# A change to a kernel

A Trainium2 kernel in Tile for eight cores. Each change is traced through the code before it is run; then its result is given, and at the end why.

## The inputs

From the reference program:

~~~python
kernel_name = 'mk_xattn_ffn_d2_seqx_r4_18616d'
~~~

The reference program's inputs, by name, type and shape, before any split over the cores:

~~~text
x: bfloat16 [32, 100, 256]
ctx_1024: bfloat16 [32, 361, 256]
L0_xattn_Wq: bfloat16 [256, 256]
L0_xattn_bq: bfloat16 [256]
L0_xattn_Wkv: bfloat16 [256, 512]
L0_xattn_bkv: bfloat16 [512]
L0_ffn_centroids: bfloat16 [8, 256]
L0_ffn_ln_g: bfloat16 [8, 256]
L0_ffn_ln_b: bfloat16 [8, 256]
L0_ffn_w1: bfloat16 [8, 1024, 256]
L0_ffn_b1: bfloat16 [8, 1024]
L0_ffn_w2: bfloat16 [8, 256, 1024]
L0_ffn_b2: bfloat16 [8, 256]
L1_xattn_Wq: bfloat16 [256, 256]
L1_xattn_bq: bfloat16 [256]
L1_xattn_Wk: bfloat16 [256, 256]
L1_xattn_bk: bfloat16 [256]
L1_xattn_Wv: bfloat16 [256, 256]
L1_xattn_bv: bfloat16 [256]
L1_xattn_Wo: bfloat16 [256, 256]
L1_xattn_bo: bfloat16 [256]
L1_xattn_g0: bfloat16 [256]
L1_xattn_b0: bfloat16 [256]
L1_xattn_g1: bfloat16 [256]
L1_xattn_b1: bfloat16 [256]
L1_ffn_Wg: bfloat16 [8, 256]
L1_ffn_W1: bfloat16 [8, 1024, 256]
L1_ffn_b1: bfloat16 [8, 1024]
L1_ffn_Wo: bfloat16 [256, 512]
L1_ffn_bo: bfloat16 [256]
~~~

## The kernel

This version passes the check below. Parts that the changes do not touch are left out, as marked.

~~~python
import concourse.bass as bass
import concourse.tile as tile
from concourse import mybir
F32 = mybir.dt.float32
BF = mybir.dt.bfloat16
ACT = mybir.ActivationFunctionType
ALU = mybir.AluOpType
AX = mybir.AxisListType
EPS = 1e-5
NB, LQ, LK, D = 4, 100, 361, 256
T = NB * LQ
LP = 368
KT = [(0, 120), (120, 120), (240, 121)]
GROUPS = [list(range(8))]
C0, C1 = 64, 128
def input_shard_spec():
    ax = ("core_a", "core_b", "hbm")
    return {
        "x": (ax, None, None),
        "ctx_1024": (ax, None, None),
        "L0_ffn_w1": (ax, None, None),
        "L0_ffn_w2": (ax, None, None),
        "L0_ffn_b1": (ax, None),
        "L0_ffn_ln_g": (ax, None),
        "L0_ffn_ln_b": (ax, None),
        "L1_ffn_W1": (ax, None, None),
        "L1_ffn_b1": (ax, None),
    }
def interleave(*gens):
    st = [[g, 0.0, float(c)] for g, c in gens]
    while st:
        s = min(st, key=lambda s: s[1] / s[2])
        try:
            s[1] += next(s[0]) or 1.0
        except StopIteration:
            st.remove(s)
def chain(*gens):
    for g in gens:
        yield from g
def kernel(tc: tile.TileContext, ins: dict, outs: list) -> None:
    nc = tc.nc
    ins = {k: v[tuple(slice(None) for _ in v.shape)] for k, v in ins.items()}
    from contextlib import ExitStack
    with ExitStack() as es:
        es.enter_context(nc.allow_low_precision(reason="bf16 matmul operands"))
        cp = es.enter_context(tc.sbuf_pool(name="const", bufs=1))
        wp = es.enter_context(tc.sbuf_pool(name="work", bufs=1))
        ps_sc = es.enter_context(tc.psum_pool(name="ps_sc", bufs=2))
        ps_av = es.enter_context(tc.psum_pool(name="ps_av", bufs=1))
        ps_h = es.enter_context(tc.psum_pool(name="ps_h", bufs=2))
        ps_yt = es.enter_context(tc.psum_pool(name="ps_yt", bufs=1))
        ps_mm = es.enter_context(tc.psum_pool(name="ps_mm", bufs=2))
        setup_es = ExitStack()
        sp = setup_es.enter_context(tc.sbuf_pool(name="setup", bufs=1))
        def sc_tile(shape, dt=F32):
            return ps_sc.tile(shape, dt, tag="sc", name="sc")
        def av_tile(shape, dt=F32):
            return ps_av.tile(shape, dt, tag="av", name="av")
        def h_tile(shape, dt=F32):
            return ps_h.tile(shape, dt, tag="h", name="h")
        def yt_tile(shape, dt=F32):
            return ps_yt.tile(shape, dt, tag="yt", name="yt")
        banks = {"mm": ps_mm, "h": ps_h, "yt": ps_yt, "sc": ps_sc, "av": ps_av}
        rot = {"list": ["mm", "h", "sc", "yt", "mm", "h", "sc", "av"], "i": 0}
        def mm_tile(shape, dt=F32):
            tag = rot["list"][rot["i"] % len(rot["list"])]
            rot["i"] += 1
            return banks[tag].tile(shape, dt, tag=tag, name=tag)
        def mmul(out, lhsT, rhs, start, stop, **kw):
            nc.tensor.matmul(out, lhsT=lhsT, rhs=rhs, start=start, stop=stop, **kw)
        V, A, G = nc.vector, nc.scalar, nc.gpsimd
        def cpy(eng, out, in_):
            if eng is A:
                A.copy(out=out, in_=in_)
            else:
                eng.tensor_copy(out=out, in_=in_)
        ident = cp.tile([128, 128], BF, name="ident")
# ... lines 78 to 80 left out
        neghalf = cp.tile([128, 2], F32, name="neghalf")
        G.memset(neghalf[:], -0.5)
        ident32 = cp.tile([128, 128], F32, name="ident32")
        V.tensor_copy(out=ident32[:], in_=ident[:])
        x_sb = sp.tile([100, NB, D], BF, name="x_sb")
        ws = cp.tile([128, 8, 2056], BF, name="ws", tag="w3A")
# ... lines 87 to 94 left out
        ctx_sb = sp.tile([128, NB, 3, D], BF, name="ctx_sb")
        def load_ctx(b):
            nc.sync.dma_start(
                out=ctx_sb[:120, b, :, :],
                in_=ins["ctx_1024"][b, 0:360, :].rearrange("(j p) d -> p j d", p=120))
        st1 = sp.tile([32, 128], BF, name="st1")
        V.memset(st1[:], 0.0)
        def rows(ap):
            return ap.flatten().rearrange("(r c) -> r c", c=128)
        A.dma_start(out=st1[2:4, :], in_=rows(ins["L0_ffn_ln_g"]))
        A.dma_start(out=st1[4:6, :], in_=rows(ins["L0_ffn_ln_b"]))
        A.dma_start(out=st1[6:14, :], in_=rows(ins["L0_ffn_b1"]))
        A.dma_start(out=st1[0:2, :], in_=rows(ins["L0_xattn_bq"]))
# ... lines 108 to 112 left out
        wq0 = sp.tile([128, 2, 256], BF, name="wq0")
        A.dma_start(out=wq0[:], in_=ins["L0_xattn_Wq"].rearrange("(k p) n -> p k n", p=128))
        wkv0 = sp.tile([128, 2, 512], BF, name="wkv0")
        A.dma_start(out=wkv0[:], in_=ins["L0_xattn_Wkv"].rearrange("(k p) n -> p k n", p=128))
        nc.sync.dma_start(out=w2n, in_=ins["L0_ffn_w2"].rearrange("o (k p) f -> p (o k) f", p=128))
        A.dma_start(out=st1[14:16, :], in_=rows(ins["L1_xattn_bq"]))
        A.dma_start(out=st1[16:24, :], in_=rows(ins["L1_ffn_b1"]))
        warm = cp.tile([128, 2], F32, name="warm")
        A.activation(out=warm[:], in_=neghalf[:], func=ACT.Exp)
# ... lines 122 to 124 left out
        def bcast(name, ap, n, pool=cp, eng=G):
            t = pool.tile([128, n], BF, name=name)
            eng.dma_start(out=t[:], in_=ap.flatten().rearrange("(o n) -> o n", o=1).broadcast_to([128, n]))
            return t
        bv0bc = bcast("bv0bc", ins["L0_xattn_bkv"][256:512], 256, sp, nc.sync)
        nat = sp.tile([128, 2, 1536], BF, name="nat")
# ... lines 131 to 136 left out
        cen = sp.tile([16, 256], BF, name="cen")
        G.dma_start(out=cen[0:8, :], in_=ins["L0_ffn_centroids"])
        G.dma_start(out=cen[8:16, :], in_=ins["L1_ffn_Wg"])
        b2p = cp.tile([128, 4, 256], BF, name="b2p")
# ... lines 141 to 152 left out
        m16 = cp.tile([128, 8], BF, name="m16")
# ... lines 154 to 158 left out
        m32 = cp.tile([128, 4], BF, name="m32")
# ... lines 160 to 164 left out
        m16x = sp.tile([128, 8, 200], BF, name="m16x")
        V.tensor_copy(out=m16x[:], in_=m16[:].unsqueeze(2).broadcast_to([128, 8, 200]))
        ones_bf = cp.tile([128, 128], BF, name="ones_bf")
        V.memset(ones_bf[:], 1.0)
        NEX = 8
        exs = [cp.tile([128, 428], BF, name="ex%d" % i) for i in range(NEX)]
        for t in exs:
            V.memset(t[:, 400:428], 0.0)
        ctxT = cp.tile([128, 2, NB * LP], BF, name="ctxT")
        V.memset(ctxT[:].rearrange("p k (b c) -> p k b c", c=LP)[:, :, :, LK:LP], 0.0)
        kT0 = cp.tile([128, 2, NB * LP], BF, name="kT0")
        V.memset(kT0[:].rearrange("p k (b c) -> p k b c", c=LP)[:, :, :, LK:LP], 0.0)
        kT1 = cp.tile([128, 2, NB * LP], BF, name="kT1")
        v1 = cp.tile([128, NB, 3, 8, 33], BF, name="v1")
        V.memset(kT1[:].rearrange("p k (b c) -> p k b c", c=LP)[:, :, :, LK:LP], 0.0)
        V.memset(v1[:, :, :, :, 32:33], 1.0)
        v0 = cp.tile([128, NB, 3, 16, 17], BF, name="v0")
        G.memset(v0[:, :, :, :, 16:17], 1.0)
        utri = cp.tile([128, 128], BF, name="utri")
        ex_n = [0]
        def next_ex():
            ex_n[0] += 1
            return exs[ex_n[0] % NEX]
        def ln_stats(src, name):
            st = wp.tile([100, 2, 6], F32, name=name + "_st", tag="st", bufs=3)
            mv = wp.tile([100, 2, 2], F32, name=name + "_mv", tag="mv", bufs=4)
            rs = wp.tile([100, 2], F32, name=name + "_rs", tag="rs", bufs=4)
            te = wp.tile([100, 2], F32, name=name + "_te", tag="te", bufs=4)
            for j in range(2):
                V.bn_stats(out=st[:, j, :], in_=src[:, j, :])
            for j in range(2):
                V.bn_aggr(out=mv[:, j, :], in_=st[:, j, :])
            G.tensor_scalar(out=te[:], in0=mv[:, :, 1], scalar1=EPS, scalar2=None, op0=ALU.add)
            G.tensor_tensor(out=rs[:], in0=te[:], in1=neghalf[:100, :], op=ALU.pow)
            return mv, rs, te
        def ln_apply(src, dst, mv, rs):
            for j in range(2):
                V.tensor_scalar(out=dst[:, j, :], in0=src[:, j, :], scalar1=mv[:, j, 0:1],
                                scalar2=rs[:, j:j + 1], op0=ALU.subtract, op1=ALU.mult)
        def to_cT(src, name, eng):
            dst = wp.tile([128, 2, 228], BF, name=name, tag="cT", bufs=2)
            G.memset(dst[:, :, 200:228], 0.0)
            p = mm_tile([128, 2, 200], BF)
            for k in range(2):
                for j in range(2):
                    nc.tensor.transpose(p[:, k, j * 100:(j + 1) * 100], src[:, j, k * 128:(k + 1) * 128],
                                        ident[:100, :100])
            cpy(eng, dst[:, :, 0:200], p[:])
            return dst
        def to_cT32(src, name, eng):
            dst = wp.tile([128, 2, 200], F32, name=name, tag="cT32", bufs=1)
            p = mm_tile([128, 2, 200], F32)
            for k in range(2):
                for j in range(2):
                    nc.tensor.transpose(p[:, k, j * 100:(j + 1) * 100], src[:, j, k * 128:(k + 1) * 128],
                                        ident32[:100, :100])
            cpy(eng, dst[:], p[:])
            return dst
        def act_t(name, h, dt=F32):
            return wp.tile([100, 2, D], dt, name="%s_%d" % (name, h), tag="%s_%d" % (name, h), bufs=1)
        x1, y0, y0T = [None, None], [None, None], [None, None]
        def ln0(h):
            xs = x_sb[:, 2 * h:2 * h + 2, :]
            mv, rs, _ = ln_stats(xs, "ln0")
            y0[h] = act_t("yb", h, BF)
            ln_apply(xs, y0[h], mv, rs)
        def add_bv0(h):
            x1[h] = act_t("xa", h)
            G.tensor_tensor(out=x1[h][:], in0=x_sb[:, 2 * h:2 * h + 2, :],
                            in1=bv0bc[:100, :].unsqueeze(1).broadcast_to([100, 2, D]), op=ALU.add)
        def ctx_tr(b, eng):
            for k in range(2):
                p = mm_tile([128, LK + 7], BF)
                for j, (o, n) in enumerate(KT):
                    nc.tensor.transpose(p[:, o:o + n], ctx_sb[:n, b, j, k * 128:(k + 1) * 128], ident[:n, :n])
                cpy(eng[k], ctxT[:, k, b * LP:b * LP + LK], p[:, :LK])
                yield 0.3
        def kproj(kT, w, off, b, eng):
            for m in range(2):
                p = mm_tile([128, LK])
                for k in range(2):
                    mmul(p[:], w[:, k, off + m * 128:off + (m + 1) * 128], ctxT[:, k, b * LP:b * LP + LK],
                         k == 0, k == 1)
                cpy(eng[m], kT[:, m, b * LP:b * LP + LK], p[:])
                yield 0.35
        def vproj(v, w, off, hd, b, eng):
            for j, (o, n) in enumerate(KT):
                p = mm_tile([128, 256])
                for k in range(2):
                    mmul(p[:], ctxT[:, k, b * LP + o:b * LP + o + 128], w[:, k, off:off + 256], k == 0, k == 1)
                cpy(eng[j], v[:n, b, j, :, 0:hd], p[:n, :].rearrange("p (h d) -> p h d", d=hd))
                yield 0.25
        def qproj0(h):
            y0T[h] = to_cT(y0[h], "y0T", V)
            out = []
            for m in range(2):
# ... lines 261 to 263 left out
                qT = wp.tile([128, 200], BF, name="qT", tag="qT", bufs=2)
                A.activation(out=qT[:], in_=p[:], func=ACT.Identity, bias=vecT[:, m:m + 1])
                q = wp.tile([128, 8, 200], BF, name="qbd", tag="qbd", bufs=3)
# ... lines 267 to 270 left out
        def att0(h, qbd):
            pend = []
            def av_part(av, m, g, ex):
                for i in range(4):
                    hh = m * 8 + g * 4 + i
                    for j, (o, n) in enumerate(KT):
                        mmul(av[:, hh, :], ex[j][:n, i * 100:i * 100 + 128], v0[:n, b, j, hh, :], j == 0, j == 2)
            for bb in range(2):
                b = 2 * h + bb
                av = av_tile([128, 16, 17])
                pend = None
                for m in range(2):
                    for g in range(2):
                        ex = []
                        for j, (o, n) in enumerate(KT):
                            p = sc_tile([128, 4, 100])
                            mmul(p[:], kT0[:, m, b * LP + o:b * LP + o + 128],
                                 qbd[m][:, g * 4:(g + 1) * 4, bb * 100:(bb + 1) * 100], True, True)
                            e = next_ex()
                            A.activation(out=e[:n, 0:400], in_=p[:n, :, :].rearrange("p h q -> p (h q)"),
                                         func=ACT.Exp, scale=0.25)
                            ex.append(e)
                            if j == 1 and pend is not None:
                                av_part(*pend)
                                pend = None
                            yield 0.3
                        pend = (av, m, g, ex)
                av_part(*pend)
                rc = wp.tile([100, 16], F32, name="rc0", tag="rc0", bufs=2)
                V.reciprocal(out=rc[:], in_=av[:100, :, 16])
                tmp = wp.tile([100, 16, 16], F32, name="tmp0", tag="tmp0", bufs=1)
                V.tensor_tensor(out=tmp[:], in0=av[:100, :, 0:16],
                                in1=rc[:].unsqueeze(2).broadcast_to([100, 16, 16]), op=ALU.mult)
                V.tensor_tensor(out=x1[h][:, bb, :], in0=x1[h][:, bb, :], in1=tmp[:].rearrange("p h d -> p (h d)"),
                                op=ALU.add)
                yield 0.3
        w1A = cp.tile([128, 8, 2056], BF, name="w1A")
        w2A = cp.tile([128, 8, 2048], BF, name="w2A")
        w3D = nc.dram_tensor("w3D", [128, 8, 2056], BF)[:, :, :]
        l1T = {nm: cp.tile([128, 2, 256], BF, name="t_" + nm) for nm in ("Wq", "Wk", "Wv", "Wo")}
        woT = cp.tile([128, 4, 256], BF, name="woT")
        cenT = cp.tile([128, 2, 16], F32, name="cenT")
        qvb = cp.tile([128, 256], F32, name="qvb")
        vecT = cp.tile([128, 24], F32, name="vecT")
        lnb = cp.tile([128, 2], BF, name="lnb")
        cc_es = ExitStack()
        cc = cc_es.enter_context(tc.collective(replica_groups=GROUPS, shared_outs=[w1A[:], w2A[:], w3D], sems=3))
        incs = []
        def bc(dst, src):
            incs.append(cc.remote_dma_broadcast_einops(dst, src, remote_sem=cc.sems[len(incs)],
                                                       repeat="R p f -> S p R f"))
        pool_es = ExitStack()
        pool_es.enter_context(tc.manual_schedule(engines={mybir.EngineType.Pool}))
        ln0(0)
        p = mm_tile([128, 32], BF)
        nc.tensor.transpose(p[:], st1[:32, :], ident[:32, :32])
        V.tensor_copy(out=vecT[:], in_=p[:, 0:24])
        V.tensor_copy(out=lnb[:], in_=vecT[:, 4:6])
        for k in range(2):
# ... lines 330 to 339 left out
        V.tensor_tensor(out=w1T[:, 2048:2056], in0=p[:], in1=vecT[:, 6:14], op=ALU.add)
        bc(w1A[:], w1T)
        for b in range(2):
            for _ in ctx_tr(b, (A, V)):
                pass
        qbd = [qproj0(0), None]
        for b in range(2):
            for _ in kproj(kT0, wkv0, 0, b, (A, V)):
                pass
            for _ in vproj(v0, wkv0, 256, 16, b, (A, V, A)):
                pass
            if b == 0:
                for h in range(2):
# ... lines 353 to 363 left out
        def setup2():
# ... lines 365 to 372 left out
            for i, dst in enumerate((w1A[:], w2A[:], w3D)):
                cc.wait_inc(cc.sems[i], incs[i], acquire=[dst])
            cc_es.close()
            for b in (2, 3):
                yield from ctx_tr(b, (V, V))
            qbd[1] = qproj0(1)
            yield 0.7
            for b in (2, 3):
# ... lines 381 to 403 left out
            V.tensor_tensor(out=qvb[:], in0=bq1bc[:], in1=bv1bc[:], op=ALU.add)
        interleave((att0(0, qbd[0]), 8.0), (setup2(), 13.0))
        rot.update(list=["mm"], i=0)
        setup_es.close()
        lp = es.enter_context(tc.sbuf_pool(name="late", bufs=1))
        w3A = cp.tile([128, 8, 2056], BF, name="w3A", tag="w3A")
        for e in range(8):
            nc.sync.dma_start(out=w3A[:, e, :], in_=w3D[:, e, :])
        PT0 = [lp.tile([128, 8, 228], BF, name="PT")]
        G.memset(PT0[0][:, :, 200:228], 0.0)
        m32x = lp.tile([128, 4, 200], BF, name="m32x")
        G.tensor_copy(out=m32x[:], in_=m32[:].unsqueeze(2).broadcast_to([128, 4, 200]))
        iota2 = lp.tile([128, C0, 2], BF, name="iota2")
        iota1 = lp.tile([128, 128, 8], BF, name="iota1")
        G.iota(iota1[:], pattern=[[1, 128], [0, 8]], base=1, channel_multiplier=0, allow_small_or_imprecise_dtypes=True)
        G.iota(iota2[:], pattern=[[1, C0], [0, 2]], base=1, channel_multiplier=0, allow_small_or_imprecise_dtypes=True)
        x2 = [None, None]
        def rank(oh):
            rk = mm_tile([128, 2, 8])
            mmul(rk[:, 0, :], utri[:100, :], oh[:, 0, :], True, True)
            mmul(rk[:, 1, :], utri[:100, :], oh[:, 1, :], True, False)
            mmul(rk[:, 1, :], ones_bf[:100, :], oh[:, 0, :], False, True)
            return rk
        def logits(src, col):
            p = mm_tile([128, 2, 8])
            for j in range(2):
                for k in range(2):
                    mmul(p[:100, j, :], src[:, k, j * 100:(j + 1) * 100], cenT[:, k, col:col + 8], k == 0, k == 1)
            return p
        def small(shape, dt, name, bufs=2):
            return wp.tile(shape, dt, name=name, tag=name, bufs=bufs)
        def ffn0(h):
            mv, rs, te = ln_stats(x1[h], "ln1")
            y1 = act_t("yf", h)
            ln_apply(x1[h], y1, mv, rs)
            r2 = small([100, 2], F32, "r2")
            G.tensor_tensor(out=r2[:], in0=mv[:, :, 1], in1=rs[:], op=ALU.mult)
            G.tensor_tensor(out=r2[:], in0=r2[:], in1=rs[:], op=ALU.mult)
            G.tensor_scalar(out=r2[:], in0=r2[:], scalar1=EPS, scalar2=None, op0=ALU.add)
            G.tensor_tensor(out=r2[:], in0=r2[:], in1=neghalf[:100, :], op=ALU.pow)
            yield 0.5
            yT = to_cT32(y1, "y1T", V)
            yield 0.5
            lg = logits(yT, 0)
            mx = small([100, 2], F32, "mx")
            V.tensor_reduce(out=mx[:], in_=lg[:100, :, :], axis=AX.X, op=ALU.max)
            oh = small([100, 2, 8], BF, "oh")
            V.tensor_tensor(out=oh[:], in0=lg[:100, :, :], in1=mx[:].unsqueeze(2).broadcast_to([100, 2, 8]),
                            op=ALU.is_equal)
            gate = small([100, 2], F32, "gate")
            A.activation(out=gate[:], in_=mx[:], func=ACT.Tanh, scale=0.5)
            yield 0.3
            rk = rank(oh)
            rm = small([100, 2, 8], BF, "rm")
            V.tensor_tensor(out=rm[:], in0=rk[:100, :, :], in1=oh[:], op=ALU.mult)
            P = lp.tile([100, 2, 4, C0, 2], BF, name="P0", tag="P")
            for j in range(2):
                V.tensor_tensor(out=P[:, j], in0=iota2[:100].unsqueeze(1).broadcast_to([100, 4, C0, 2]),
                                in1=rm[:, j, :].rearrange("p (r e) -> p r e", e=2).unsqueeze(2).broadcast_to([100, 4, C0, 2]),
                                op=ALU.is_equal)
            xh = act_t("yb", h, BF)
            for j in range(2):
                V.tensor_scalar(out=xh[:, j, :], in0=y1[:, j, :], scalar1=r2[:, j:j + 1], scalar2=None, op0=ALU.mult)
            V.tensor_scalar(out=gate[:], in0=gate[:], scalar1=0.5, scalar2=0.5, op0=ALU.mult, op1=ALU.add)
            G.tensor_tensor(out=x1[h][:], in0=x1[h][:], in1=y1[:], op=ALU.add)
            yield 0.3
            xg = lp.tile([128, 2, 8 * C0], BF, name="xg0", tag="xg")
            for m in range(2):
                p = mm_tile([128, 8 * C0])
                for j in range(2):
                    mmul(p[:], xh[:, j, m * 128:(m + 1) * 128], P[:, j].rearrange("p r c e -> p (r c e)"),
                         j == 0, j == 1)
                cpy((A, V)[m], xg[:, m, :].rearrange("p (r e c) -> p r c e", e=2, r=4),
                    p[:].rearrange("p (r c e) -> p r c e", e=2, r=4))
                yield 0.5
            p = mm_tile([128, 4, 200], BF)
            for pr in range(4):
                for j in range(2):
                    nc.tensor.transpose(p[:, pr, j * 100:(j + 1) * 100],
                                        P[:, j, pr].rearrange("p c e -> p (c e)"),
                                        ident[:100, :100])
            PT = PT0[0]
            V.tensor_copy(out=PT[:, 0:4, 0:200], in_=p[:])
            yield 0.4
            y2 = lp.tile([128, 4, 256], BF, name="y2", tag="z")
            hq = []
            def stage2(e, hT, yt):
                for m in range(2):
                    for fb in range(8):
                        mmul(yt[:, m, e % 4, :], w2A[:, e, fb * 256 + m * 128:fb * 256 + (m + 1) * 128],
                             hT[:, fb, :], fb == 0, fb == 7)
            def close4(q, yt):
                ys = lp.tile([128, 2, 2, C0, 2], BF, name="ys", tag="ys", bufs=2)
                for m in range(2):
                    cpy((A, V)[m], ys[:, m], yt[:, m].rearrange("p (r e) c -> p r c e", e=2))
                pt = mm_tile([128, 2, 256], BF)
                for pr in range(2):
                    for m in range(2):
                        nc.tensor.transpose(pt[:, pr, m * 128:(m + 1) * 128],
                                            ys[:, m, pr].rearrange("p c e -> p (c e)"), ident[:])
                V.tensor_tensor(out=y2[:, 2 * q:2 * q + 2, :], in0=pt[:], in1=b2p[:, 2 * q:2 * q + 2, :], op=ALU.add)
            prev = None
            yt = None
            for e in range(8):
                hp = h_tile([128, 8, C0])
                mmul(hp[:], ident[:], w1A[:, e, 2048:2056].unsqueeze(2).broadcast_to([128, 8, C0]), True, False,
                     skip_group_check=True)
                for fb in range(8):
                    for k in range(2):
                        mmul(hp[:, fb, :], w1A[:, e, k * 1024 + fb * 128:k * 1024 + (fb + 1) * 128],
                             xg[:, k, e * C0:(e + 1) * C0], False, fb == 7 and k == 1, skip_group_check=True)
                hT = lp.tile([128, 8, C0], BF, name="hT", tag="hT", bufs=3)
                if e % 2:
                    A.activation(out=hT[:], in_=hp[:], func=ACT.Relu)
                else:
                    V.tensor_scalar(out=hT[:], in0=hp[:], scalar1=0.0, scalar2=None, op0=ALU.max)
                yield 0.7
                if prev is not None:
                    if prev[0] % 4 == 0:
                        yt = yt_tile([128, 2, 4, C0])
                    stage2(prev[0], prev[1], yt)
                    yield 0.5
                    if prev[0] == 3:
                        close4(0, yt)
                        yield 0.4
                prev = (e, hT)
            stage2(7, prev[1], yt)
            close4(1, yt)
            yield 0.6
            x2[h] = act_t("xb", h)
            for j in range(2):
                p = mm_tile([128, 256])
                for pr in range(4):
                    mmul(p[:], PT[:, pr, j * 100:j * 100 + 128], y2[:, pr, :], pr == 0, pr == 3)
                V.scalar_tensor_tensor(out=x2[h][:, j, :], in0=p[:100, :], scalar=gate[:, j:j + 1],
                                       in1=x1[h][:, j, :], op0=ALU.mult, op1=ALU.add)
                yield 0.4
        def kv1(b, eng):
            yield from kproj(kT1, l1T["Wk"], 0, b, eng[0:2])
            yield from vproj(v1, l1T["Wv"], 0, 32, b, eng)
        x3, y3 = [None, None], [None, None]
        def att1(h):
            mv, rs, _ = ln_stats(x2[h], "ln2")
            yq = act_t("yb", h, BF)
            ln_apply(x2[h], yq, mv, rs)
            yield 0.5
            yqT = to_cT(yq, "yqT", V)
            yield 0.3
            qb = wp.tile([128, 2, 4, 200], BF, name="qbd1", tag="qbd", bufs=3)
            for m in range(2):
                p = mm_tile([128, 200])
                for k in range(2):
                    mmul(p[:], l1T["Wq"][:, k, m * 128:(m + 1) * 128], yqT[:, k, 0:200], k == 0, k == 1)
                qT = wp.tile([128, 200], BF, name="qT", tag="qT", bufs=2)
                A.activation(out=qT[:], in_=p[:], func=ACT.Identity, bias=vecT[:, 14 + m:15 + m])
                V.tensor_tensor(out=qb[:, m, :, :], in0=qT[:].unsqueeze(1).broadcast_to([128, 4, 200]),
                                in1=m32x[:], op=ALU.mult)
                yield 0.4
            O = act_t("xa", h)
            for j in range(2):
                p = mm_tile([128, 256])
                for k in range(2):
                    mmul(p[:], yqT[:, k, j * 100:j * 100 + 128], l1T["Wq"][:, k, :], k == 0, k == 1)
                V.tensor_tensor(out=O[:, j, :], in0=p[:100, :], in1=qvb[:100, :], op=ALU.add)
                yield 0.3
            for bb in range(2):
                b = 2 * h + bb
                av = av_tile([128, 8, 33])
                pend = None
                def av_part(m, ex):
                    for i in range(4):
                        hh = m * 4 + i
                        for j, (o, n) in enumerate(KT):
                            mmul(av[:, hh, :], ex[j][:n, i * 100:i * 100 + 128], v1[:n, b, j, hh, :], j == 0, j == 2)
                for m in range(2):
                    ex = []
                    for j, (o, n) in enumerate(KT):
                        p = sc_tile([128, 4, 100])
                        mmul(p[:], kT1[:, m, b * LP + o:b * LP + o + 128], qb[:, m, :, bb * 100:(bb + 1) * 100],
                             True, True)
                        e = next_ex()
                        A.activation(out=e[:n, 0:400], in_=p[:n, :, :].rearrange("p h q -> p (h q)"),
                                     func=ACT.Exp, scale=0.0625)
                        ex.append(e)
                        if j == 1 and pend is not None:
                            av_part(*pend)
                            pend = None
                        yield 0.35
                    pend = (m, ex)
                av_part(*pend)
                rc = small([100, 8], F32, "rc1")
                V.reciprocal(out=rc[:], in_=av[:100, :, 32])
                tmp = wp.tile([100, 8, 32], F32, name="tmp1", tag="tmp0", bufs=1)
                V.tensor_tensor(out=tmp[:], in0=av[:100, :, 0:32],
                                in1=rc[:].unsqueeze(2).broadcast_to([100, 8, 32]), op=ALU.mult)
                V.tensor_tensor(out=O[:, bb, :], in0=O[:, bb, :], in1=tmp[:].rearrange("p h d -> p (h d)"), op=ALU.add)
                yield 0.4
            def bc2(t):
                return t[:100, :].unsqueeze(1).broadcast_to([100, 2, D])
            mv, rs, _ = ln_stats(O, "ln3")
            On = act_t("yf", h)
            ln_apply(O, On, mv, rs)
            V.tensor_tensor(out=On[:], in0=On[:], in1=bc2(g0bc), op=ALU.mult)
            V.tensor_tensor(out=On[:], in0=On[:], in1=bc2(b0bc), op=ALU.add)
            Ob = act_t("yb", h, BF)
            A.copy(out=Ob[:], in_=On[:])
            yield 0.5
            OT = to_cT(Ob, "OT", V)
            yield 0.5
            O2 = act_t("xa", h)
            for j in range(2):
                p = mm_tile([128, 256])
                for k in range(2):
                    mmul(p[:], OT[:, k, j * 100:j * 100 + 128], l1T["Wo"][:, k, :], k == 0, k == 1)
                tmp = wp.tile([100, 256], F32, name="tmp2", tag="tmp0", bufs=1)
                V.tensor_tensor(out=tmp[:], in0=p[:100, :], in1=bo1bc[:100, :], op=ALU.add)
                V.scalar_tensor_tensor(out=O2[:, j, :], in0=tmp[:], scalar=0.0, in1=On[:, j, :],
                                       op0=ALU.max, op1=ALU.add)
                yield 0.4
            mv, rs, _ = ln_stats(O2, "ln4")
            x3[h] = act_t("yf", h)
            ln_apply(O2, x3[h], mv, rs)
            V.tensor_tensor(out=x3[h][:], in0=x3[h][:], in1=bc2(g1bc), op=ALU.mult)
            G.tensor_tensor(out=x2[h][:], in0=x2[h][:], in1=bc2(b1bc), op=ALU.add)
            V.tensor_tensor(out=x3[h][:], in0=x3[h][:], in1=x2[h][:], op=ALU.add)
            yield 0.4
        ob = cp.tile([100, NB, D], BF, name="ob")
        def ffn1(h):
            mv, rs, _ = ln_stats(x3[h], "ln5")
            y3 = act_t("xb", h)
            ln_apply(x3[h], y3, mv, rs)
            y3b = act_t("yb", h, BF)
            A.copy(out=y3b[:], in_=y3[:])
            yield 0.5
            yT = to_cT32(y3, "y3T", V)
            yield 0.5
            gl = logits(yT, 8)
            m8 = small([100, 2, 8], F32, "m8")
            for j in range(2):
                V.max(out=m8[:, j, :], in_=gl[:100, j, :])
            mk = small([100, 2, 8], BF, "mk")
            V.tensor_tensor(out=mk[:], in0=gl[:100, :, :], in1=m8[:, :, 1:2].broadcast_to([100, 2, 8]), op=ALU.is_ge)
            ee = small([100, 2, 8], F32, "ee")
            V.tensor_tensor(out=ee[:], in0=gl[:100, :, :], in1=m8[:, :, 0:1].broadcast_to([100, 2, 8]),
                            op=ALU.subtract)
            yield 0.2
            rk = rank(mk)
            A.activation(out=ee[:], in_=ee[:], func=ACT.Exp)
            rm = small([100, 2, 8], BF, "rm")
            V.tensor_tensor(out=rm[:], in0=rk[:100, :, :], in1=mk[:], op=ALU.mult)
            P = lp.tile([100, 2, C1, 8], BF, name="P1", tag="P")
            for j in range(2):
                V.tensor_tensor(out=P[:, j], in0=iota1[:100, 0:C1, :],
                                in1=rm[:, j, :].unsqueeze(1).broadcast_to([100, C1, 8]), op=ALU.is_equal)
            yield 0.2
            xg = lp.tile([128, 2, 8 * C1], BF, name="xg1", tag="xg")
            for nb in range(2):
                for m in range(2):
                    p = mm_tile([128, 512])
                    for j in range(2):
                        mmul(p[:], y3b[:, j, m * 128:(m + 1) * 128],
                             P[:, j, 64 * nb:64 * nb + 64, :].rearrange("p c e -> p (c e)"), j == 0, j == 1)
                    cpy((A, V)[m], xg[:, m, :].rearrange("p (e c) -> p c e", e=8)[:, 64 * nb:64 * nb + 64, :],
                        p[:].rearrange("p (c e) -> p c e", e=8))
                    yield 0.5
            ss = small([100, 2], F32, "ss")
            V.tensor_reduce(out=ss[:], in_=ee[:], axis=AX.X, op=ALU.add)
            G.tensor_tensor(out=ee[:], in0=ee[:], in1=mk[:], op=ALU.mult)
            s2 = small([100, 2], F32, "s2")
            V.tensor_reduce(out=s2[:], in_=ee[:], axis=AX.X, op=ALU.add)
            den = small([100, 2], F32, "den")
            V.scalar_tensor_tensor(out=den[:], in0=ss[:], scalar=1e-9, in1=s2[:], op0=ALU.mult, op1=ALU.add)
            V.reciprocal(out=den[:], in_=den[:])
            cs = small([100, 2], F32, "cs")
            V.tensor_tensor(out=cs[:], in0=s2[:], in1=den[:], op=ALU.mult)
            comb = small([100, 2, 8], BF, "comb")
            V.tensor_tensor(out=comb[:], in0=ee[:], in1=den[:].unsqueeze(2).broadcast_to([100, 2, 8]), op=ALU.mult)
            for j in range(2):
                V.tensor_tensor(out=P[:, j], in0=P[:, j], in1=comb[:, j, :].unsqueeze(1).broadcast_to([100, C1, 8]),
                                op=ALU.mult)
            yield 0.1
            for j in range(2):
                V.scalar_tensor_tensor(out=x3[h][:, j, :], in0=bofbc[:100, :], scalar=cs[:, j:j + 1],
                                       in1=x3[h][:, j, :], op0=ALU.mult, op1=ALU.add)
            z = lp.tile([128, 8, 256], BF, name="z", tag="z")
            PT = PT0[0]
            zt = [None]
            def stage2(e, g):
                if e % 2 == 0:
                    zt[0] = yt_tile([128, 2, 256])
                for hb in range(4):
                    mmul(zt[0][:, e % 2, :], g[:, hb, :], woT[:, hb, :], hb == 0, hb == 3)
                if e % 2 == 1:
                    cpy(A, z[:, e - 1:e + 1, :], zt[0][:])
            prev = None
            for e in range(8):
                sg = lp.tile([128, 4, C1], BF, name="sg", tag="sg", bufs=2)
                g = lp.tile([128, 4, C1], BF, name="g", tag="hT", bufs=3)
                for half in (1, 0):
                    hp = h_tile([128, 4, C1])
                    mmul(hp[:], ident[:], w3A[:, e, 2048 + 4 * half:2052 + 4 * half].unsqueeze(2).broadcast_to([128, 4, C1]),
                         True, False, skip_group_check=True)
                    for fb in range(4):
                        f = half * 4 + fb
                        for k in range(2):
                            mmul(hp[:, fb, :], w3A[:, e, k * 1024 + f * 128:k * 1024 + (f + 1) * 128],
                                 xg[:, k, e * C1:(e + 1) * C1], False, fb == 3 and k == 1, skip_group_check=True)
                    if half:
                        A.activation(out=sg[:], in_=hp[:], func=ACT.Tanh, scale=0.5)
                    else:
                        V.scalar_tensor_tensor(out=g[:], in0=sg[:], scalar=1.0, in1=hp[:], op0=ALU.add, op1=ALU.mult)
                    yield 0.7
                if e in (1, 2):
                    q = e - 1
                    p = mm_tile([128, 4, 200], BF)
                    for i in range(4):
                        for j in range(2):
                            nc.tensor.transpose(p[:, i, j * 100:(j + 1) * 100], P[:, j, :, 4 * q + i], ident[:100, :100])
                    V.tensor_copy(out=PT[:, 4 * q:4 * q + 4, 0:200], in_=p[:])
                    yield 0.4
                if prev is not None:
                    stage2(*prev)
                    yield 0.5
                prev = (e, g)
            stage2(*prev)
            yield 0.5
            for j in range(2):
                p = mm_tile([128, 256])
                for e in range(8):
                    mmul(p[:], PT[:, e, j * 100:j * 100 + 128], z[:, e, :], e == 0, e == 7)
                V.tensor_tensor(out=ob[:, 2 * h + j, :], in0=p[:100, :], in1=x3[h][:, j, :], op=ALU.add)
                yield 0.9
        interleave((att0(1, qbd[1]), 8.0), (ffn0(0), 15.0))
        interleave((ffn0(1), 15.0), (chain(kv1(0, (V, A, V)), kv1(1, (V, A, V)), att1(0)), 14.0))
        oD = nc.dram_tensor("oD", [100, 8, NB * D], BF)[:, :, :]
        out_es = ExitStack()
        cc = out_es.enter_context(tc.collective(replica_groups=GROUPS, shared_outs=[oD], sems=1))
        interleave((chain(kv1(2, (V, A, V)), kv1(3, (V, A, V)), att1(1)), 14.0), (ffn1(0), 19.0))
        for _ in ffn1(1):
            pass
        inc = cc.remote_dma_broadcast_einops(oD, ob[:].rearrange("p b d -> p (b d)"),
                                             remote_sem=cc.sems[0], repeat="R p f -> S p R f")
        cc.wait_inc(cc.sems[0], inc, acquire=[oD])
        out_es.close()
        for r in range(8):
            eng = nc.sync if r % 2 else nc.scalar
            eng.dma_start(out=outs[0][r * 4:(r + 1) * 4, :, :].rearrange("b q d -> q b d"),
                          in_=oD[:, r, :].rearrange("p (b d) -> p b d", b=NB))
        pool_es.close()
~~~

## The check

Each version is built for the chip and then run in the instruction-level simulator with its race detector on. The run must end, and the outputs must be finite and agree with the reference within bounds. A version can fail by a data race, a semaphore race, a deadlock, NaN or inf, wrong values, a read of memory that it has not written, or a refusal by the build. The simulator fills memory that was never written with NaN and refuses most reads of bytes that still belong to an earlier tile. Tile gives a tile its slot at its first write; tiles of one tag take their slots in the order in which the code first writes them, while other ready work may be reordered; a deadlock over slots is found when the kernel is built.

## Change 1, to the kernel above

~~~diff
--- before.py
+++ after.py
@@ -26,6 +26,14 @@
         "L1_ffn_W1": (ax, None, None),
         "L1_ffn_b1": (ax, None),
     }
+def timeline(*gens):
+    st = [[g, float(t0)] for g, t0 in gens]
+    while st:
+        s = min(st, key=lambda s: s[1])
+        try:
+            s[1] += next(s[0]) or 1.0
+        except StopIteration:
+            st.remove(s)
 def interleave(*gens):
     st = [[g, 0.0, float(c)] for g, c in gens]
     while st:
@@ -293,7 +301,7 @@
                             if j == 1 and pend is not None:
                                 av_part(*pend)
                                 pend = None
-                            yield 0.3
+                            yield 0.42
                         pend = (av, m, g, ex)
                 av_part(*pend)
                 rc = wp.tile([100, 16], F32, name="rc0", tag="rc0", bufs=2)
@@ -303,7 +311,7 @@
                                 in1=rc[:].unsqueeze(2).broadcast_to([100, 16, 16]), op=ALU.mult)
                 V.tensor_tensor(out=x1[h][:, bb, :], in0=x1[h][:, bb, :], in1=tmp[:].rearrange("p h d -> p (h d)"),
                                 op=ALU.add)
-                yield 0.3
+                yield 0.8
         w1A = cp.tile([128, 8, 2056], BF, name="w1A")
         w2A = cp.tile([128, 8, 2048], BF, name="w2A")
         w3D = nc.dram_tensor("w3D", [128, 8, 2056], BF)[:, :, :]
@@ -441,9 +449,9 @@
             G.tensor_tensor(out=r2[:], in0=r2[:], in1=rs[:], op=ALU.mult)
             G.tensor_scalar(out=r2[:], in0=r2[:], scalar1=EPS, scalar2=None, op0=ALU.add)
             G.tensor_tensor(out=r2[:], in0=r2[:], in1=neghalf[:100, :], op=ALU.pow)
-            yield 0.5
+            yield 2.5
             yT = to_cT32(y1, "y1T", V)
-            yield 0.5
+            yield 1.2
             lg = logits(yT, 0)
             mx = small([100, 2], F32, "mx")
             V.tensor_reduce(out=mx[:], in_=lg[:100, :, :], axis=AX.X, op=ALU.max)
@@ -452,7 +460,7 @@
                             op=ALU.is_equal)
             gate = small([100, 2], F32, "gate")
             A.activation(out=gate[:], in_=mx[:], func=ACT.Tanh, scale=0.5)
-            yield 0.3
+            yield 1.0
             rk = rank(oh)
             rm = small([100, 2, 8], BF, "rm")
             V.tensor_tensor(out=rm[:], in0=rk[:100, :, :], in1=oh[:], op=ALU.mult)
@@ -466,7 +474,7 @@
                 V.tensor_scalar(out=xh[:, j, :], in0=y1[:, j, :], scalar1=r2[:, j:j + 1], scalar2=None, op0=ALU.mult)
             V.tensor_scalar(out=gate[:], in0=gate[:], scalar1=0.5, scalar2=0.5, op0=ALU.mult, op1=ALU.add)
             G.tensor_tensor(out=x1[h][:], in0=x1[h][:], in1=y1[:], op=ALU.add)
-            yield 0.3
+            yield 1.8
             xg = lp.tile([128, 2, 8 * C0], BF, name="xg0", tag="xg")
             for m in range(2):
                 p = mm_tile([128, 8 * C0])
@@ -475,7 +483,7 @@
                          j == 0, j == 1)
                 cpy((A, V)[m], xg[:, m, :].rearrange("p (r e c) -> p r c e", e=2, r=4),
                     p[:].rearrange("p (r c e) -> p r c e", e=2, r=4))
-                yield 0.5
+                yield 0.7
             p = mm_tile([128, 4, 200], BF)
             for pr in range(4):
                 for j in range(2):
@@ -484,7 +492,7 @@
                                         ident[:100, :100])
             PT = PT0[0]
             V.tensor_copy(out=PT[:, 0:4, 0:200], in_=p[:])
-            yield 0.4
+            yield 0.6
             y2 = lp.tile([128, 4, 256], BF, name="y2", tag="z")
             hq = []
             def stage2(e, hT, yt):
@@ -517,7 +525,7 @@
                     A.activation(out=hT[:], in_=hp[:], func=ACT.Relu)
                 else:
                     V.tensor_scalar(out=hT[:], in0=hp[:], scalar1=0.0, scalar2=None, op0=ALU.max)
-                yield 0.7
+                yield 0.6
                 if prev is not None:
                     if prev[0] % 4 == 0:
                         yt = yt_tile([128, 2, 4, C0])
@@ -525,11 +533,11 @@
                     yield 0.5
                     if prev[0] == 3:
                         close4(0, yt)
-                        yield 0.4
+                        yield 0.6
                 prev = (e, hT)
             stage2(7, prev[1], yt)
             close4(1, yt)
-            yield 0.6
+            yield 1.2
             x2[h] = act_t("xb", h)
             for j in range(2):
                 p = mm_tile([128, 256])
@@ -537,7 +545,7 @@
                     mmul(p[:], PT[:, pr, j * 100:j * 100 + 128], y2[:, pr, :], pr == 0, pr == 3)
                 V.scalar_tensor_tensor(out=x2[h][:, j, :], in0=p[:100, :], scalar=gate[:, j:j + 1],
                                        in1=x1[h][:, j, :], op0=ALU.mult, op1=ALU.add)
-                yield 0.4
+                yield 0.6
         def kv1(b, eng):
             yield from kproj(kT1, l1T["Wk"], 0, b, eng[0:2])
             yield from vproj(v1, l1T["Wv"], 0, 32, b, eng)
@@ -546,9 +554,9 @@
             mv, rs, _ = ln_stats(x2[h], "ln2")
             yq = act_t("yb", h, BF)
             ln_apply(x2[h], yq, mv, rs)
-            yield 0.5
+            yield 2.5
             yqT = to_cT(yq, "yqT", V)
-            yield 0.3
+            yield 0.8
             qb = wp.tile([128, 2, 4, 200], BF, name="qbd1", tag="qbd", bufs=3)
             for m in range(2):
                 p = mm_tile([128, 200])
@@ -558,14 +566,14 @@
                 A.activation(out=qT[:], in_=p[:], func=ACT.Identity, bias=vecT[:, 14 + m:15 + m])
                 V.tensor_tensor(out=qb[:, m, :, :], in0=qT[:].unsqueeze(1).broadcast_to([128, 4, 200]),
                                 in1=m32x[:], op=ALU.mult)
-                yield 0.4
+                yield 0.7
             O = act_t("xa", h)
             for j in range(2):
                 p = mm_tile([128, 256])
                 for k in range(2):
                     mmul(p[:], yqT[:, k, j * 100:j * 100 + 128], l1T["Wq"][:, k, :], k == 0, k == 1)
                 V.tensor_tensor(out=O[:, j, :], in0=p[:100, :], in1=qvb[:100, :], op=ALU.add)
-                yield 0.3
+                yield 0.4
             for bb in range(2):
                 b = 2 * h + bb
                 av = av_tile([128, 8, 33])
@@ -588,7 +596,7 @@
                         if j == 1 and pend is not None:
                             av_part(*pend)
                             pend = None
-                        yield 0.35
+                        yield 0.42
                     pend = (m, ex)
                 av_part(*pend)
                 rc = small([100, 8], F32, "rc1")
@@ -597,7 +605,7 @@
                 V.tensor_tensor(out=tmp[:], in0=av[:100, :, 0:32],
                                 in1=rc[:].unsqueeze(2).broadcast_to([100, 8, 32]), op=ALU.mult)
                 V.tensor_tensor(out=O[:, bb, :], in0=O[:, bb, :], in1=tmp[:].rearrange("p h d -> p (h d)"), op=ALU.add)
-                yield 0.4
+                yield 0.8
             def bc2(t):
                 return t[:100, :].unsqueeze(1).broadcast_to([100, 2, D])
             mv, rs, _ = ln_stats(O, "ln3")
@@ -607,9 +615,9 @@
             V.tensor_tensor(out=On[:], in0=On[:], in1=bc2(b0bc), op=ALU.add)
             Ob = act_t("yb", h, BF)
             A.copy(out=Ob[:], in_=On[:])
-            yield 0.5
+            yield 4.0
             OT = to_cT(Ob, "OT", V)
-            yield 0.5
+            yield 0.8
             O2 = act_t("xa", h)
             for j in range(2):
                 p = mm_tile([128, 256])
@@ -619,14 +627,14 @@
                 V.tensor_tensor(out=tmp[:], in0=p[:100, :], in1=bo1bc[:100, :], op=ALU.add)
                 V.scalar_tensor_tensor(out=O2[:, j, :], in0=tmp[:], scalar=0.0, in1=On[:, j, :],
                                        op0=ALU.max, op1=ALU.add)
-                yield 0.4
+                yield 0.8
             mv, rs, _ = ln_stats(O2, "ln4")
             x3[h] = act_t("yf", h)
             ln_apply(O2, x3[h], mv, rs)
             V.tensor_tensor(out=x3[h][:], in0=x3[h][:], in1=bc2(g1bc), op=ALU.mult)
             G.tensor_tensor(out=x2[h][:], in0=x2[h][:], in1=bc2(b1bc), op=ALU.add)
             V.tensor_tensor(out=x3[h][:], in0=x3[h][:], in1=x2[h][:], op=ALU.add)
-            yield 0.4
+            yield 4.5
         ob = cp.tile([100, NB, D], BF, name="ob")
         def ffn1(h):
             mv, rs, _ = ln_stats(x3[h], "ln5")
@@ -634,9 +642,9 @@
             ln_apply(x3[h], y3, mv, rs)
             y3b = act_t("yb", h, BF)
             A.copy(out=y3b[:], in_=y3[:])
-            yield 0.5
+            yield 3.0
             yT = to_cT32(y3, "y3T", V)
-            yield 0.5
+            yield 0.9
             gl = logits(yT, 8)
             m8 = small([100, 2, 8], F32, "m8")
             for j in range(2):
@@ -646,7 +654,7 @@
             ee = small([100, 2, 8], F32, "ee")
             V.tensor_tensor(out=ee[:], in0=gl[:100, :, :], in1=m8[:, :, 0:1].broadcast_to([100, 2, 8]),
                             op=ALU.subtract)
-            yield 0.2
+            yield 1.0
             rk = rank(mk)
             A.activation(out=ee[:], in_=ee[:], func=ACT.Exp)
             rm = small([100, 2, 8], BF, "rm")
@@ -655,7 +663,7 @@
             for j in range(2):
                 V.tensor_tensor(out=P[:, j], in0=iota1[:100, 0:C1, :],
                                 in1=rm[:, j, :].unsqueeze(1).broadcast_to([100, C1, 8]), op=ALU.is_equal)
-            yield 0.2
+            yield 2.0
             xg = lp.tile([128, 2, 8 * C1], BF, name="xg1", tag="xg")
             for nb in range(2):
                 for m in range(2):
@@ -665,7 +673,7 @@
                              P[:, j, 64 * nb:64 * nb + 64, :].rearrange("p c e -> p (c e)"), j == 0, j == 1)
                     cpy((A, V)[m], xg[:, m, :].rearrange("p (e c) -> p c e", e=8)[:, 64 * nb:64 * nb + 64, :],
                         p[:].rearrange("p (c e) -> p c e", e=8))
-                    yield 0.5
+                    yield 0.6
             ss = small([100, 2], F32, "ss")
             V.tensor_reduce(out=ss[:], in_=ee[:], axis=AX.X, op=ALU.add)
             G.tensor_tensor(out=ee[:], in0=ee[:], in1=mk[:], op=ALU.mult)
@@ -681,7 +689,7 @@
             for j in range(2):
                 V.tensor_tensor(out=P[:, j], in0=P[:, j], in1=comb[:, j, :].unsqueeze(1).broadcast_to([100, C1, 8]),
                                 op=ALU.mult)
-            yield 0.1
+            yield 0.5
             for j in range(2):
                 V.scalar_tensor_tensor(out=x3[h][:, j, :], in0=bofbc[:100, :], scalar=cs[:, j:j + 1],
                                        in1=x3[h][:, j, :], op0=ALU.mult, op1=ALU.add)
@@ -712,7 +720,7 @@
                         A.activation(out=sg[:], in_=hp[:], func=ACT.Tanh, scale=0.5)
                     else:
                         V.scalar_tensor_tensor(out=g[:], in0=sg[:], scalar=1.0, in1=hp[:], op0=ALU.add, op1=ALU.mult)
-                    yield 0.7
+                    yield 0.9
                 if e in (1, 2):
                     q = e - 1
                     p = mm_tile([128, 4, 200], BF)
@@ -733,14 +741,19 @@
                     mmul(p[:], PT[:, e, j * 100:j * 100 + 128], z[:, e, :], e == 0, e == 7)
                 V.tensor_tensor(out=ob[:, 2 * h + j, :], in0=p[:100, :], in1=x3[h][:, j, :], op=ALU.add)
                 yield 0.9
-        interleave((att0(1, qbd[1]), 8.0), (ffn0(0), 15.0))
-        interleave((ffn0(1), 15.0), (chain(kv1(0, (V, A, V)), kv1(1, (V, A, V)), att1(0)), 14.0))
         oD = nc.dram_tensor("oD", [100, 8, NB * D], BF)[:, :, :]
         out_es = ExitStack()
-        cc = out_es.enter_context(tc.collective(replica_groups=GROUPS, shared_outs=[oD], sems=1))
-        interleave((chain(kv1(2, (V, A, V)), kv1(3, (V, A, V)), att1(1)), 14.0), (ffn1(0), 19.0))
-        for _ in ffn1(1):
-            pass
+        def open_out():
+            yield 0.1
+            state["cc"] = out_es.enter_context(tc.collective(replica_groups=GROUPS, shared_outs=[oD], sems=1))
+        state = {}
+        e3 = (V, A, V)
+        timeline((chain(ffn0(0), att1(0), ffn1(0)), 0.0),
+                 (chain(att0(1, qbd[1]), ffn0(1), att1(1), ffn1(1)), 0.01),
+                 (chain(kv1(0, e3), kv1(1, e3)), 15.0),
+                 (chain(kv1(2, e3), kv1(3, e3)), 27.0),
+                 (open_out(), 60.0))
+        cc = state["cc"]
         inc = cc.remote_dma_broadcast_einops(oD, ob[:].rearrange("p b d -> p (b d)"),
                                              remote_sem=cc.sems[0], repeat="R p f -> S p R f")
         cc.wait_inc(cc.sems[0], inc, acquire=[oD])
~~~

### Trace

1. The hunks, in order.
- `timeline` is added: it always resumes the generator with the smallest clock.
- `att0`: yields become 0.42 and 0.8.
- `ffn0`, `att1`, `ffn1`: only yield lengths change. They touch tags P, xg, z, hT, sg, cT32, tmp0, PSUM tags mm, h, yt, sc, av, and the single `PT0[0]`.
- Tail: three `interleave` groups and the plain `ffn1(1)` loop become one `timeline` of five generators. `tc.collective` with `shared_outs=[oD]` moves into `open_out`. `state` and `e3` are new names.

2. Names. `state = {}` stands after `def open_out()` but before any generator is resumed, so the closure finds it. `open_out` starts at 60.0 and enters the collective at 60.1. The loop ends only when `st` is empty, so `cc = state["cc"]` is set, ahead of the broadcast. `oD` is made earlier and is first written by that broadcast. This closes.

3. Clocks, since code order now follows them.
- `att0(1)`: 2 × (12 × 0.42 + 0.8) = 11.68.
- `ffn0`: 8.5 before the expert loop, 8.9 in it, 1.2 and 1.2 after, 19.8 in all.
- `att1`: 5.5 + 2 × 3.32 + 10.9 = 23.04.
- `ffn1`: 9.8 before the loop, 18.7 in it, 0.5 and 1.8 after, 30.8.
- Chain one: `ffn0(0)` 0 to 19.8, `att1(0)` to 42.84, `ffn1(0)` to 73.64.
- Chain two: `att0(1)` 0.01 to 11.69, `ffn0(1)` to 31.49, `att1(1)` to 54.53, `ffn1(1)` to 85.33.

4. Are k and v of layer 1 written before they are read? `kv1(0)` and `kv1(1)` take 1.45 each, 15.0 to 17.9. `att1(0)` reads `kT1` from 19.8 + 5.5 = 25.3. `kv1(2)` and `kv1(3)` run 27 to 29.9, and `att1(1)` reads from 36.99. The writes come first in code, so the reads depend on them. This closes.

5. The tag av has one slot and its tile lives over many yields. `att0(1)` uses it up to 11.69, `att1(0)` from 25.3 to about 31.9, `att1(1)` from 36.99. The lives do not cross. The `exs` rotation is likewise used by one attention at a time.

6. Do the two `ffn0` halves collide?
- P: half 0 reads it last in the PT transposes at 7.9; half 1 first writes at 11.69 + 4.7 = 16.39.
- xg: half 0 reads it last before its loop ends at 17.4; half 1 writes at 18.19.
- yt and h: half 1's loop starts at 20.19.
- PT: half 0's final products are at 18.6 and 19.2; half 1 overwrites at 19.59.
- y2 (tag z): half 1 writes first well after 20.19.
All are disjoint. The tag cT32 lives from 2.5 to 3.7, then 14.19 to 15.39, so it is clear too.

7. The tag mm has two slots after `rot.update(list=["mm"], i=0)`. Every tile of it in these functions is written and read between two yields: `lg`, `gl`, `rk`, the projections, `pt`. No foreign first write comes between its first write and its last read.

8. Do the two `ffn1` halves collide? Half 0's loop starts at 42.84 + 9.8 = 52.64 and ends at 71.34. Half 1 starts at 54.53, makes P at 59.43, xg from 61.43, and enters its loop at 64.33. The loops overlap for about 7 units. P just escapes: half 0's last transposes of P are at 58.94 (e = 2), before 59.43.

9. xg in detail. `xg = lp.tile([128, 2, 8 * C1], BF, name="xg1", tag="xg")` uses pool `lp` with bufs=1. Half 0's loop reads `xg[:, k, e * C1:(e + 1) * C1]` for every e:
- e=3 at 59.84 and 60.74
- e=4 at 62.14 and 63.04
- e=5 at 64.44 and 65.34
- e=6 at 66.74 and 67.64
- e=7 at 69.04 and 69.94
Half 1's first write to its own xg, the `cpy` at 61.43, must wait until half 0's xg is released, hence until the e=7 matmuls. By itself this need not hang, because later ready matmuls may be issued ahead of it.

10. Can half 0 reach e=7 while half 1 waits? It needs tag h, `ps_h` with bufs=2. First writes in code order from 64.33:
- 64.33: half 1, e=0, half=1 (H1a)
- 64.44: half 0, e=5, half=1 (H0a)
- 65.23: half 1, e=0, half=0 (H1b)
- 65.34: half 0, e=5, half=0 (H0b)
The first write of each is `mmul(hp[:], ident[:], w3A[:, e, ...], True, False, ...)`, which does not need xg, so H1a can take a slot. Its other 8 matmuls read half 1's xg, and `A.activation(out=sg[:], in_=hp[:], ...)` comes after them, so H1a cannot be released. H0a takes the other slot, finishes with its Tanh and frees it. H1b is next in tag order and takes that slot, and it also needs half 1's xg. H0b now has no slot.

11. The cycle: H0b waits for H1a or H1b; both wait for half 1's xg; that waits for the release of half 0's xg; that waits for half 0's e=5, e=6 and e=7 reads, which include H0b. If the scheduler delays H1a, H0b still cannot be first written before H1a and H1b, since tiles of a tag are first written in code order. Reordering other work does not open it.

12. Does the mm tag alter this? Half 1's gather tiles at 61.43 and 62.03 may hold both mm slots waiting on xg. That adds waiters and frees nothing. In the old code `for _ in ffn1(1)` ran wholly after `ffn1(0)`, so half 0's xg reads all came before half 1's write.

13. Remaining places.
- `zt` in yt, bufs=1, is held across yields between an even and an odd e; half 1's first one at about 68.3 also falls among half 0's.
- z, bufs=1: half 0 reads it at 71.84 and 72.74, while half 1 writes at about 71.
- `PT0[0]` is one tile with no new slot. Half 1's transposes at 67.93 (e=1) overwrite it before half 0's output products at 71.84 and 72.74, so half 0 would use half 1's matrix. This would be a wrong-value fault if the kernel ran.

14. Weighing. The PT overwrite would give finite wrong numbers, but only in a run. The cycle over xg and h slots follows from code order on every schedule and is met when the kernel is built. The forecast is a deadlock over slots, between the two overlapping `ffn1` halves.

Verdict before the run: it deadlocks (chance of passing: 3 in 100).

### Result

The version deadlocked.

~~~text
concourse.bass_interp.DeadlockException: Deadlock detected!
Tile mm_2468 (needed by I-2469, InstMatmult from kernel.py::78) is waiting for a slot of tag 'mm' (without tag= or offset=, a tile's tag is its name) of pool 'ps_mm' (bufs=2); all of that tag's slots are held by mm_2442, mm_2451.
Tile xg1_2441 (needed by I-2445, InstTensorCopy from kernel.py::82) is waiting for a slot of tag 'xg' of pool 'late' (bufs=1); all of that tag's slots are held by xg1_2219.
Tile h_2535 (needed by I-2536, InstMatmult from kernel.py::78) is waiting for a slot of tag 'h' (without tag= or offset=, a tile's tag is its name) of pool 'ps_h' (bufs=2); all of that tag's slots are held by h_2511, h_2524.
If the tiles on a line above must be live at the same time, raise bufs= for their tag or give some of them another tag.
Core 0, ins I-2470, InstMatmult from kernel.py::78 deadlocked waiting for instruction I-2469, InstMatmult from kernel.py::78 to start in instruction I-2470
Core 0, ins I-2471, InstTensorCopy from kernel.py::82 deadlocked waiting for instruction I-2470, InstMatmult from kernel.py::78 to complete in instruction I-2471
Core 0, ins I-2484, InstMatmult from kernel.py::78 deadlocked waiting for instruction I-2469, InstMatmult from kernel.py::78 to start in instruction I-2484
Core 0, ins I-2486, InstTensorCopy from kernel.py::84 deadlocked waiting for instruction I-2485, InstMatmult from kernel.py::78 to complete in instruction I-2486
Core 0, ins I-2486, InstTensorCopy from kernel.py::84 deadlocked waiting for instruction I-2469, InstMatmult from kernel.py::78 to start in instruction I-2486
Core 0, ins I-2499, InstTensorTensor from kernel.py::690 deadlocked waiting for instruction I-2469, InstMatmult from kernel.py::78 to complete in instruction I-2499
Core 0, ins I-2499, InstTensorTensor from kernel.py::690 deadlocked waiting for instruction I-2484, InstMatmult from kernel.py::78 to complete in instruction I-2499
[cut]
~~~

## Trying a fix

Steps 9 to 12 found this fault: xg1_2441 waits behind xg1_2219, mm_2442 and mm_2451 hold both mm slots, and h_2535 waits behind h_2511 and h_2524. A repair has to start ffn1(1) later, which also mends step 13's PT0[0], z and zt overlaps.

~~~diff
--- before.py
+++ after.py
@@ -750,5 +750,6 @@
         e3 = (V, A, V)
         timeline((chain(ffn0(0), att1(0), ffn1(0)), 0.0),
-                 (chain(att0(1, qbd[1]), ffn0(1), att1(1), ffn1(1)), 0.01),
+                 (chain(att0(1, qbd[1]), ffn0(1), att1(1)), 0.01),
+                 (ffn1(1), 64.0),
                  (chain(kv1(0, e3), kv1(1, e3)), 15.0),
                  (chain(kv1(2, e3), kv1(3, e3)), 27.0),
~~~

With ffn1(1) at 64.0, its xg comes at 70.9, after the last read at 69.94; its h tiles start at 73.8, its PT write is at 77.4 and its z write at 80.5, all past 72.74. att1(1) ends at 54.53, so x3[1] exists. P at 68.9 follows 58.94. The remaining risk is a fault that the build hid, such as the collective opened mid-timeline; the message names no slot outside this overlap. Chance of passing: 86 in 100.

The patched version passed the check.

The run confirms that starting `ffn1(1)` at 64.0 removes the deadlock; the patched version was not run on a chip. The patch cures the fault and keeps the timeline, but gives up the early overlap from 54.53. "A repair has to start ffn1(1) later" is too strong: a wait inside `ffn1`, before P, held until half 0's output products are written, would also separate the halves. No run tested the `PT0[0]` mend alone.

## Why change 1 failed

By the settled point on slots, Tile gives a tile its slot at its first write, and tiles of one tag are first written in code order. A tile of a full tag therefore waits for an earlier one's release, even where that release depends on work queued behind it. The kernel before the change was protected by `for _ in ffn1(1)`, which ran wholly after `ffn1(0)`.

On a chip. The build stops while the instructions are being ordered, so no program exists and nothing reaches a chip.

The trace in hindsight. The forecast of a deadlock was right. Steps 9 and 11 decided it: one `xg` slot, two h slots, code order.

Step 10 is false in "finishes with its Tanh and frees it" and in "takes that slot", said of H1b. The message shows both h slots held by `h_2511` and `h_2524`, with `h_2535` waiting. Counting one id per tile and per instruction (an inference), the holders are H1a and H0a and the waiter is H1b. Step 10 overlooked that H0a's Tanh first writes an `sg` tile, queued behind half 1's.

Step 11 inherits this: "both wait for half 1's xg" fails for H1b, which waits for a slot. The cycle stands in this form: H0b is queued behind H1b, H1b waits for a slot held by H1a or H0a, H1a waits for half 1's xg and H0a for its `sg` tile behind half 1's, and half 1's xg waits for reads of half 0's xg that include H0b's.

The clocks recount correctly. Step 12's waiters are confirmed by `mm_2442` and `mm_2451`. Step 13's PT overwrite at 67.93, before the products at 71.84, was never reached; in the patched version it comes at 77.4, after both products.

To carry over. When a change lets two runs of one generator overlap, compare each shared tag's bufs with the tiles then live, and follow the code order of first writes for every tag, small ones such as `sg` included, as well as single tiles reused without a new slot.
